# A change to a kernel

A Trainium2 kernel in Tile for eight cores. Each change is traced through the code before it is run; then its result is given, and at the end why.

## The inputs

From the reference program:

~~~python
kernel_name = 'mk_macaron_d1_jaxref_r2_50e679'
~~~

The reference program's inputs, by name, type and shape, before any split over the cores:

~~~text
L0_attn_x: bfloat16 [4, 4096, 512]
L0_attn_qkv_w: bfloat16 [1536, 512]
L0_attn_qkv_b: bfloat16 [1536]
L0_attn_rpb: bfloat16 [16, 25]
L0_attn_proj_w: bfloat16 [512, 512]
L0_attn_proj_b: bfloat16 [512]
L0_ffn_weight: bfloat16 [512, 512]
L0_ffn_bias: bfloat16 [512]
~~~

## The kernel

This version passes the check below.

~~~python
import concourse.bass as bass
from concourse import mybir
from concourse.libnrt import PhysicalAddress, get_dma_mask_from_physical, logical_to_physical_core_id
from concourse.masks import make_identity
A = mybir.AluOpType
F32 = mybir.dt.float32
BF = mybir.dt.bfloat16
I16 = mybir.dt.int16
ET = mybir.EngineType
ACT = mybir.ActivationFunctionType
AX = mybir.AxisListType.X
NTOK = 16384
OWN = 2048
HALO = 6
LOC = OWN + 2 * HALO
QH = 52
QP = 2 * QH
NB = 10
KPAD = 2092
QPAD = NB * 2 * QP
SCALE = 32 ** -0.5
EPS = 1e-5
def input_shard_spec():
    return {}
def kernel(tc, ins, outs):
    nc = tc.nc
    xin = ins["L0_attn_x"].rearrange("b l d -> (b l) d")
    wqkv, bqkv = ins["L0_attn_qkv_w"], ins["L0_attn_qkv_b"]
    rpb, wp, bp = ins["L0_attn_rpb"], ins["L0_attn_proj_w"], ins["L0_attn_proj_b"]
    wf, bf = ins["L0_ffn_weight"], ins["L0_ffn_bias"]
    out = outs[0].rearrange("b l d -> (b l) d")
    pid = nc.partition_id()
    import contextlib
    with contextlib.ExitStack() as es:
        ec = es.enter_context
        const = ec(tc.sbuf_pool(name="const", bufs=1))
        big = ec(tc.sbuf_pool(name="big", bufs=1))
        wk = ec(tc.sbuf_pool(name="wk", bufs=2))
        sm = ec(tc.sbuf_pool(name="sm", bufs=4))
        cp = ec(tc.sbuf_pool(name="cp", bufs=2))
        xld = ec(tc.sbuf_pool(name="xld", bufs=4))
        pmm = ec(tc.psum_pool(name="pmm", bufs=2))
        ptr = ec(tc.psum_pool(name="ptr", bufs=2))
        psS = ec(tc.psum_pool(name="psS", bufs=2))
        pso = ec(tc.psum_pool(name="pso", bufs=2))
        def perm_view(ap):
            return ap.rearrange("p (b j) -> p j b", b=16)
        def jb(ap):
            return ap.rearrange("p (j b) -> p j b", b=16)
        gath = nc.dram_tensor("gath", [7, 8, 256, 512], BF)
        wfn = cp.tile([128, 4, 512], BF, name="wn")
        for rt in range(4):
            nc.sync.dma_start(out=wfn[:, rt, :], in_=wf[:, :].rearrange("(b j) i -> j b i", j=32)[8 * rt:8 * rt + 8])
        xcur = {}
        def load_x(g):
            t = xld.tile([128, 2, 512], BF, name="xs")
            nc.sync.dma_start(out=t[:], in_=xin[bass.ds(pid * OWN + 256 * g, 256), :].rearrange("(t p) d -> p t d", p=128))
            xcur[g] = t
        load_x(0)
        xh = big.tile([12, 512], BF, name="xh")
        nc.sync.dma_start(out=xh[0:6, :], in_=xin[bass.ds((pid + 7) % 8 * OWN + (OWN - 6), 6), :])
        nc.sync.dma_start(out=xh[6:12, :], in_=xin[bass.ds((pid + 1) % 8 * OWN, 6), :])
        load_x(1)
        wqn = {}
        def load_wq(c):
            t = cp.tile([128, 4, 512], BF, name="wn")
            nc.scalar.dma_start(out=t[:], in_=wqkv[512 * c:512 * c + 512, :].rearrange("(t p) d -> p t d", p=128))
            wqn[c] = t
        load_wq(0)
        bq = const.tile([128, 12], BF, name="bq")
        nc.scalar.dma_start(out=bq[:], in_=bqkv[:].rearrange("(t p) -> p t", p=128))
        rp = const.tile([16, 25], BF, name="rp")
        nc.scalar.dma_start(out=rp[:], in_=rpb[:, :])
        brow = const.tile([128, 2, 512], BF, name="brow")
        nc.scalar.dma_start(out=brow[:, 0, :], in_=bf[:].unsqueeze(0).broadcast_to([128, 512]))
        nc.scalar.dma_start(out=brow[:, 1, :], in_=bp[:].unsqueeze(0).broadcast_to([128, 512]))
        ident = const.tile([128, 128], BF, name="ident")
        make_identity(nc, ident[:])
        mhalf = const.tile([128, 1], F32, name="mhalf")
        nc.vector.memset(mhalf[:], -0.5)
        bqf = const.tile([128, 12], F32, name="bqf")
        nc.vector.tensor_copy(bqf[:], bq[:])
        hb = const.tile([128, 512], BF, name="hb")
        nc.gpsimd.tensor_scalar(jb(hb[:]), perm_view(brow[:, 0, :]), 0.5, None, A.mult)
        xnT = big.tile([128, 4, KPAD], BF, name="xnT")
        QT = big.tile([128, 4, QPAD], BF, name="QT")
        KT = big.tile([128, 4, KPAD], BF, name="KT")
        aT = QT
        x1 = big.tile([128, 16, 512], BF, name="x1")
        x1h = big.tile([128, 512], BF, name="x1h")
        nc.gpsimd.memset(xnT[:, :, LOC:KPAD], 0.0)
        nc.gpsimd.memset(QT[:, :, OWN:QPAD], 0.0)
        nc.gpsimd.memset(KT[:, :, LOC:KPAD], 0.0)
        NV = 3
        vbuf = []
        for i in range(NV):
            vb = big.tile([128, 16, 33], BF, name=f"vb{i}")
            nc.gpsimd.memset(vb[:, :, 32:33], 1.0)
            vbuf.append(vb)
        NE = 6
        ebuf = []
        en = [0]
        for i in range(NE):
            eb = big.tile([128, 428], BF, name=f"eb{i}")
            nc.gpsimd.memset(eb[:, 416:428], 1.0)
            ebuf.append(eb)
        N = 128
        scr = [nc.dram_tensor(f"scr{k}", [16, 64, N], BF) for k in range(2)]
        er = const.tile([16, 2, N], BF, name="er")
        nc.vector.memset(er[:], 0.0)
        exr = const.tile([16, 25], BF, name="exr")
        nc.scalar.activation(exr[:], rp[:], ACT.Exp)
        rev = const.tile([16, 25], BF, name="rev")
        for idx in range(25):
            nc.gpsimd.tensor_copy(rev[:, 24 - idx:25 - idx], exr[:, idx:idx + 1])
        nc.gpsimd.tensor_copy(er[:, 0, 0:1], rev[:, 18:19])
        nc.gpsimd.tensor_copy(er[:, 0, N - 12:N], rev[:, 6:18])
        nc.gpsimd.tensor_copy(er[:, 1, 0:7], rev[:, 18:25])
        nc.gpsimd.tensor_copy(er[:, 1, N - 18:N], rev[:, 0:18])
        for k in range(2):
            nc.scalar.dma_start(out=scr[k][:, :, :], in_=er[:, k, :].unsqueeze(1).broadcast_to([16, 64, N]))
        tmid = big.tile([128, 4, 4, QH], BF, name="tmid")
        tfull = big.tile([128, 4, 4, 6], BF, name="tfull")
        tfirst = big.tile([128, 4, 4, QH], BF, name="tfirst")
        tlast = big.tile([128, 4, 4, QH], BF, name="tlast")
        def toep(s, i0, n, j):
            flat = s[:, :, :].rearrange("h a n -> h (a n)")
            v = flat[:, 0:64 * (N - 1)].rearrange("h (p m) -> p h m", m=N - 1)
            return v[:, :, i0:i0 + n].rearrange("p (r j) m -> p r j m", j=4)[:, :, j, :]
        for j in range(4):
            for half in range(2):
                nc.sync.dma_start(out=tmid[64 * half:64 * half + 64, j, :, :], in_=toep(scr[0], 0, QH, j))
                nc.sync.dma_start(out=tfull[64 * half:64 * half + 64, j, :, :], in_=toep(scr[1], 14 * half, 6, j))
        pm = const.tile([128, 1], F32, name="pm")
        nc.gpsimd.memset(pm[:], 1.0)
        def keep(p0, lo, hi):
            nc.gpsimd.affine_select(out=pm[p0:p0 + 64, :], in_=pm[p0:p0 + 64, :], pattern=[[0, 1]], compare_op=A.is_ge,
                                    fill=0.0, base=-lo, channel_multiplier=1)
            nc.gpsimd.affine_select(out=pm[p0:p0 + 64, :], in_=pm[p0:p0 + 64, :], pattern=[[0, 1]], compare_op=A.is_ge,
                                    fill=0.0, base=hi, channel_multiplier=-1)
        keep(0, 6, 18)
        keep(64, 13, 25)
        var = big.tile([128, 2, 16, 6], BF, name="var")
        nc.vector.tensor_scalar(var[:, 0, :, :], tfull[:].rearrange("p j r i -> p (j r) i"), pm[:, 0:1], None, A.mult)
        for half, i0 in ((0, 0), (1, 14)):
            nc.vector.tensor_copy(var[64 * half:64 * half + 64, 1, :, :],
                                  tmid[64 * half:64 * half + 64].rearrange("p j r i -> p (j r) i")[:, :, i0:i0 + 6])
        sel = big.tile([128, 16, 6], BF, name="sel")
        nc.sync.dma_start(out=sel[0:64, :, :], in_=var[0:64, bass.ds(pid % 2, 1), :, :].rearrange("p o c i -> p (o c) i"))
        nc.sync.dma_start(out=sel[64:128, :, :], in_=var[64:128, bass.ds((pid + 1) % 2, 1), :, :].rearrange("p o c i -> p (o c) i"))
        nc.gpsimd.tensor_copy(tfirst[:], tmid[:])
        nc.gpsimd.tensor_copy(tlast[:], tmid[:])
        nc.gpsimd.tensor_copy(tfirst[0:64].rearrange("p j r i -> p (j r) i")[:, :, 0:6], sel[0:64, :, :])
        nc.gpsimd.tensor_copy(tlast[64:128].rearrange("p j r i -> p (j r) i")[:, :, 14:20], sel[64:128, :, :])
        def quant(st, y, P, G, rstd=None, post=1.0):
            ab = wk.tile([128, 2, 512], BF, name=f"ab{st}")
            yv = y[0:P, 0:G, :]
            nc.vector.tensor_scalar(ab[0:P, 0:G, :].bitcast(I16), yv.bitcast(I16), 0x7fff, None, A.bitwise_and)
            yield
            t = wk.tile([128, 2, 256], BF, name=f"tree{st}")
            nc.vector.tensor_tensor(t[0:P, 0:G, :], ab[0:P, 0:G, 0:256], ab[0:P, 0:G, 256:512], A.max)
            n = 128
            while n >= 16:
                nc.vector.tensor_tensor(t[0:P, 0:G, 0:n], t[0:P, 0:G, 0:n], t[0:P, 0:G, n:2 * n], A.max)
                n //= 2
            yield
            am = t[0:P, 0:G, 0:16]
            a = sm.tile([128, 2, 16], F32, name="a")
            av = a[0:P, 0:G, :]
            nc.vector.tensor_scalar(av, am, 1.0 / 7.5, 1e-30, A.mult, A.max)
            rf = sm.tile([128, 2, 16], F32, name="rf")
            nc.vector.reciprocal(rf[0:P, 0:G, :], av)
            d = sm.tile([128, 2, 16], BF, name="d")
            nc.vector.tensor_copy(d[0:P, 0:G, :], rf[0:P, 0:G, :])
            sb = sm.tile([128, 2, 16], BF, name="sb")
            sbv = sb[0:P, 0:G, :]
            yield
            v = wk.tile([128, 2, 512], BF, name=f"v{st}")
            for g in range(G):
                nc.gpsimd.tensor_tensor(jb(v[0:P, g, :]), jb(y[0:P, g, :]),
                                        d[0:P, g, :].unsqueeze(1).broadcast_to([P, 32, 16]), A.mult)
            yield
            if rstd is not None:
                s = sm.tile([128, 2, 16], F32, name="s")
                nc.gpsimd.tensor_tensor(s[0:P, 0:G, :], am, rstd[0:P, 0:G].unsqueeze(2).broadcast_to([P, G, 16]), A.mult)
                nc.gpsimd.tensor_scalar(sbv, s[0:P, 0:G, :], 1e-30, None, A.max)
            else:
                nc.gpsimd.tensor_scalar(sbv, av, post, None, A.mult)
            vv = v[0:P, 0:G, :]
            Mv = ab[0:P, 0:G, :]
            nc.vector.tensor_scalar(Mv.bitcast(I16), vv.bitcast(I16), 0x7f80, 0x40, A.bitwise_and, A.bitwise_or)
            nc.vector.tensor_scalar(Mv, Mv, 1.5, 16.0, A.max, A.mult)
            yield
            nc.vector.tensor_tensor(vv, vv, Mv, A.add)
            nc.vector.tensor_tensor(vv, vv, Mv, A.subtract)
            yield
            xd = v
            for g in range(G):
                nc.vector.tensor_tensor(jb(xd[0:P, g, :]), jb(v[0:P, g, :]),
                                        sb[0:P, g, :].unsqueeze(1).broadcast_to([P, 32, 16]), A.mult)
            yield
            return xd
        def run(*gens):
            live = [g for g in gens if g is not None]
            while live:
                for g in list(live):
                    try:
                        next(g)
                    except StopIteration:
                        live.remove(g)
        wfT = const.tile([128, 4, 512], BF, name="wfT")
        wqT = const.tile([128, 4, 1536], BF, name="wqT")
        wpT = const.tile([128, 4, 512], BF, name="wpT")
        def prep_wf(g):
            y = wk.tile([128, 2, 512], BF, name="y0")
            for u in range(2):
                nc.scalar.copy(jb(y[:, u, :]), perm_view(wfn[:, 2 * g + u, :]))
            yield
            wd = yield from quant(0, y, 128, 2, None, post=0.5)
            for u in range(2):
                ps = ptr.tile([128, 4, 128], BF, name="tr")
                for k in range(4):
                    nc.tensor.transpose(ps[:, k, :], wd[:, u, 128 * k:128 * k + 128], ident[:])
                nc.scalar.copy(wfT[:, :, 128 * (2 * g + u):128 * (2 * g + u) + 128], ps[:])
                yield
        def prep_wq(c):
            if c:
                load_wq(c)
            for rt in range(4 * c, 4 * c + 4):
                src = wk.tile([128, 512], BF, name="wpm")
                (nc.gpsimd.tensor_copy if rt % 2 else nc.vector.tensor_copy)(jb(src[:]), perm_view(wqn[c][:, rt % 4, :]))
                ps = ptr.tile([128, 4, 128], BF, name="tr")
                for k in range(4):
                    nc.tensor.transpose(ps[:, k, :], src[:, 128 * k:128 * k + 128], ident[:])
                nc.scalar.copy(wqT[:, :, 128 * rt:128 * rt + 128], ps[:])
                yield
        bpe = const.tile([128, 512], BF, name="bpe")
        def prep_wp():
            wpn = cp.tile([128, 4, 512], BF, name="wn")
            for rt in range(4):
                nc.scalar.dma_start(out=wpn[:, rt, :], in_=wp[:, :].rearrange("(b j) i -> j b i", j=32)[8 * rt:8 * rt + 8])
            for rt in range(4):
                ps = ptr.tile([128, 4, 128], BF, name="tr")
                for k in range(4):
                    nc.tensor.transpose(ps[:, k, :], wpn[:, rt, 128 * k:128 * k + 128], ident[:])
                nc.scalar.copy(wpT[:, :, 128 * rt:128 * rt + 128], ps[:])
                yield
            bvb = wk.tile([128, 4, 128], BF, name="bvb")
            nc.gpsimd.tensor_copy(bvb[:], bq[:, 8:12].unsqueeze(2).broadcast_to([128, 4, 128]))
            ps = pmm.tile([128, 512], F32, name="mm")
            for k in range(4):
                nc.tensor.matmul(ps[:], lhsT=bvb[:, k, :], rhs=wpT[:, k, :], start=(k == 0), stop=(k == 3))
            nc.vector.tensor_tensor(jb(bpe[:]), jb(ps[:]), perm_view(brow[:, 1, :]), A.add)
            yield
        def rstd_from(vals, P, G, scale, eps):
            ve = sm.tile([128, 2], F32, name="ve")
            nc.gpsimd.tensor_scalar(ve[0:P, 0:G], vals, scale, eps, A.mult, A.add)
            rs = sm.tile([128, 2], F32, name="rs")
            nc.gpsimd.tensor_tensor(rs[0:P, 0:G], ve[0:P, 0:G], mhalf[0:P, 0:1].broadcast_to([P, G]), A.pow)
            return rs
        Q2 = 7.5 * 7.5
        def ffn_mm(st, xd, P, G):
            ps = ptr.tile([128, 4, 2, 128], BF, name="tr")
            for g in range(G):
                for k in range(4):
                    nc.tensor.transpose(ps[:, k, g, 0:P], xd[0:P, g, 128 * k:128 * k + 128], ident[0:P, 0:P])
            xT = wk.tile([128, 4, 2, 128], BF, name=f"xT{st}")
            nc.scalar.copy(xT[:, :, 0:G, 0:P], ps[:, :, 0:G, 0:P])
            yield
            for g in range(G):
                po = pmm.tile([128, 512], F32, name="mm")
                for k in range(4):
                    nc.tensor.matmul(po[0:P, :], lhsT=xT[:, k, g, 0:P], rhs=wfT[:, k, :], start=(k == 0), stop=(k == 3))
                yield g, po
        res = {}
        def A1(g):
            halo = g < 0
            P, G = (12, 1) if halo else (128, 2)
            def src(u):
                return xh[:, :] if halo else xcur[g][:, u, :]
            mv = sm.tile([128, 2, 2], F32, name="mv")
            y = wk.tile([128, 2, 512], BF, name="y0")
            nm = sm.tile([128, 2], F32, name="nm")
            for u in range(G):
                st = sm.tile([128, 6], F32, name="st")
                nc.vector.bn_stats(st[0:P, :], src(u))
                nc.vector.bn_aggr(mv[0:P, u, :], st[0:P, :])
            nc.vector.tensor_scalar(nm[0:P, 0:G], mv[0:P, 0:G, 0], -1.0, None, A.mult)
            yield
            for u in range(G):
                nc.scalar.activation(jb(y[0:P, u, :]), perm_view(src(u)), ACT.Identity, bias=nm[0:P, u:u + 1])
            rs = rstd_from(mv[0:P, 0:G, 1], P, G, Q2, Q2 * EPS)
            yield
            xd = yield from quant(0, y, P, G, rs)
            xb = wk.tile([128, 2, 512], BF, name="xb")
            for u in range(G):
                nc.gpsimd.tensor_tensor(jb(xb[0:P, u, :]), perm_view(src(u)), jb(hb[0:P, :]), A.add)
            res["A", g] = (xd, xb)
        def A2(g):
            halo = g < 0
            P, G = (12, 1) if halo else (128, 2)
            xd, xb = res.pop(("A", g))
            sums = sm.tile([128, 2], F32, name="sums")
            ssq = sm.tile([128, 2], F32, name="ssq")
            nm2 = sm.tile([128, 2], F32, name="nm2")
            dsts = [x1h[0:P, :]] if halo else [x1[:, 2 * g + u, :] for u in range(G)]
            for it in ffn_mm(0, xd, P, G):
                if it is None:
                    yield
                    continue
                u, po = it
                nc.vector.scalar_tensor_tensor(dsts[u], po[0:P, :], 1.0, xb[0:P, u, :], A.mult, A.add, accum_out=sums[0:P, u:u + 1])
                yield
            nc.vector.tensor_scalar(nm2[0:P, 0:G], sums[0:P, 0:G], -1.0 / 512, None, A.mult)
            for u in range(G):
                jk = wk.tile([128, 512], BF, name="jk")
                nc.scalar.activation(jk[0:P, :], dsts[u], ACT.Square, bias=nm2[0:P, u:u + 1], accum_out=ssq[0:P, u:u + 1])
            yield
            rs2 = rstd_from(ssq[0:P, 0:G], P, G, 1.0 / 512, EPS)
            yield
            xn = wk.tile([128, 2, 512], BF, name="xn")
            for u in range(G):
                nc.vector.tensor_scalar(xn[0:P, u, :], dsts[u], nm2[0:P, u:u + 1], rs2[0:P, u:u + 1], A.add, A.mult)
            yield
            ps = ptr.tile([128, 4, 2, 128], BF, name="tr")
            for u in range(G):
                for k in range(4):
                    nc.tensor.transpose(ps[:, k, u, 0:P], xn[0:P, u, 128 * k:128 * k + 128], ident[0:P, 0:P])
            if halo:
                nc.scalar.copy(xnT[:, :, 0:6], ps[:, :, 0, 0:6])
                nc.scalar.copy(xnT[:, :, OWN + 6:OWN + 12], ps[:, :, 0, 6:12])
            else:
                c = 6 + 256 * g
                nc.scalar.copy(xnT[:, :, c:c + 256], ps[:].rearrange("p k u t -> p k (u t)"))
                for u in range(G):
                    nc.gpsimd.tensor_tensor(dsts[u], dsts[u], bpe[:], A.add)
            yield
        def B(g):
            c0, n = 6 + 256 * g, 256
            for r2 in range(2):
                ps = pmm.tile([128, 2, 256], F32, name="mm")
                for rr in range(2):
                    r = 2 * r2 + rr
                    for k in range(4):
                        nc.tensor.matmul(ps[:, rr, :], lhsT=wqT[:, k, 128 * r:128 * r + 128], rhs=xnT[:, k, c0:c0 + n],
                                         start=(k == 0), stop=(k == 3))
                for rr in range(2):
                    r = 2 * r2 + rr
                    nc.scalar.activation(QT[:, r, c0 - 6:c0 - 6 + n], ps[:, rr, :], ACT.Identity, bias=bqf[:, r:r + 1])
                yield
                ps = pmm.tile([128, 2, 256], F32, name="mm")
                for rr in range(2):
                    r = 4 + 2 * r2 + rr
                    for k in range(4):
                        nc.tensor.matmul(ps[:, rr, :], lhsT=wqT[:, k, 128 * r:128 * r + 128], rhs=xnT[:, k, c0:c0 + n],
                                         start=(k == 0), stop=(k == 3))
                nc.scalar.copy(KT[:, 2 * r2:2 * r2 + 2, c0:c0 + n], ps[:])
                yield
        def Bhalo():
            ps = pmm.tile([128, 4, 2, 6], F32, name="mm")
            for r in range(4):
                for e, c0 in enumerate((0, OWN + 6)):
                    for k in range(4):
                        nc.tensor.matmul(ps[:, r, e, :], lhsT=wqT[:, k, 512 + 128 * r:512 + 128 * r + 128],
                                         rhs=xnT[:, k, c0:c0 + 6], start=(k == 0), stop=(k == 3))
            for e, c0 in enumerate((0, OWN + 6)):
                nc.scalar.copy(KT[:, :, c0:c0 + 6], ps[:, :, e, :])
            yield
        def C(b):
            Es = []
            vbs = []
            for pr in range(2):
                q0 = QP * (2 * b + pr)
                vb = vbuf[(2 * b + pr) % NV]
                ps = pmm.tile([128, 512], F32, name="mm")
                for k in range(4):
                    for half in range(2):
                        s0 = q0 + QH * half
                        nc.tensor.matmul(ps[64 * half:64 * half + 64, :], lhsT=xnT[:, k, s0:s0 + 64],
                                         rhs=wqT[:, k, 1024:1536], start=(k == 0), stop=(k == 3))
                nc.scalar.copy(vb[:, :, 0:32], ps[:].rearrange("p (h d) -> p h d", h=16))
                vbs.append(vb)
                yield
            for jp in range(2):
                sp = [psS.tile([128, 2, 4, QH], F32, name="S") for _ in range(2)]
                for pr in range(2):
                    for r in range(4):
                        for half in range(2):
                            s0 = QP * (2 * b + pr) + QH * half
                            for jj in range(2):
                                j = 2 * jp + jj
                                nc.tensor.matmul(sp[jj][64 * half:64 * half + 64, pr, r, :],
                                                 lhsT=KT[32 * j:32 * j + 32, r, s0:s0 + 64],
                                                 rhs=QT[32 * j:32 * j + 32, r, s0:s0 + QH], start=True, stop=True)
                yield
                for jj in range(2):
                    j = 2 * jp + jj
                    Ef = ebuf[en[0] % NE]
                    en[0] += 1
                    E = Ef[:, 0:416].rearrange("p (a r q) -> p a r q", a=2, r=4)
                    nc.scalar.activation(E, sp[jj][:], ACT.Exp, scale=SCALE)
                    if b in (0, NB - 1):
                        for pr in range(2):
                            tab = tfirst if (b == 0 and pr == 0) else (tlast if (b == NB - 1 and pr == 1) else tmid)
                            nc.vector.tensor_tensor(E[:, pr], E[:, pr], tab[:, j], A.mult)
                    else:
                        nc.vector.tensor_tensor(E, E, tmid[:, j].unsqueeze(1).broadcast_to([128, 2, 4, QH]), A.mult)
                    Es.append(Ef)
                    yield
            for pr in range(2):
                q0 = QP * (2 * b + pr)
                at = wk.tile([128, 16, 32], BF, name="at")
                for hf in range(2):
                    po = pso.tile([128, 8, 33], F32, name="po")
                    for hh in range(8):
                        h = 8 * hf + hh
                        j, r = h % 4, h // 4
                        for half in range(2):
                            e0 = QH * (4 * pr + r)
                            nc.tensor.matmul(po[64 * half:64 * half + 64, hh, :], lhsT=Es[j][64 * half:64 * half + 64, e0:e0 + 64],
                                             rhs=vbs[pr][64 * half:64 * half + 64, h, :], start=True, stop=True)
                    rc = sm.tile([128, 8], F32, name="rc")
                    nc.vector.reciprocal(rc[:], po[:, :, 32])
                    nc.vector.tensor_tensor(at[:, 8 * hf:8 * hf + 8, :], po[:, :, 0:32],
                                            rc[:].unsqueeze(2).broadcast_to([128, 8, 32]), A.mult)
                    yield
                ps2 = ptr.tile([128, 4, 128], BF, name="tr")
                for k in range(4):
                    nc.tensor.transpose(ps2[:, k, :], at[:, 4 * k:4 * k + 4, :].rearrange("p h d -> p (h d)"), ident[:])
                for half in range(2):
                    nc.scalar.copy(aT[:, :, q0 + QH * half:q0 + QH * half + QH], ps2[:, :, 64 * half:64 * half + QH])
                yield
        def D1(t2):
            G = 2
            sums = sm.tile([128, 2], F32, name="sums")
            ssq = sm.tile([128, 2], F32, name="ssq")
            nm2 = sm.tile([128, 2], F32, name="nm2")
            x2 = wk.tile([128, 2, 512], BF, name="x2")
            y = wk.tile([128, 2, 512], BF, name="y1")
            for g in range(G):
                t = 2 * t2 + g
                ps = pmm.tile([128, 512], F32, name="mm")
                for k in range(4):
                    nc.tensor.matmul(ps[:], lhsT=aT[:, k, 128 * t:128 * t + 128], rhs=wpT[:, k, :], start=(k == 0), stop=(k == 3))
                nc.vector.scalar_tensor_tensor(x2[:, g, :], ps[:], 1.0, x1[:, t, :], A.mult, A.add, accum_out=sums[:, g:g + 1])
                yield
            nc.vector.tensor_scalar(nm2[:, 0:G], sums[:, 0:G], -1.0 / 512, None, A.mult)
            for g in range(G):
                nc.vector.tensor_scalar(y[:, g, :], x2[:, g, :], nm2[:, g:g + 1], None, A.add)
                jk = wk.tile([128, 512], BF, name="jk")
                nc.scalar.activation(jk[:], x2[:, g, :], ACT.Square, bias=nm2[:, g:g + 1], accum_out=ssq[:, g:g + 1])
            yield
            rs = rstd_from(ssq[:, 0:G], 128, G, Q2 / 512, Q2 * EPS)
            xd = yield from quant(1, y, 128, G, rs)
            for g in range(G):
                nc.gpsimd.tensor_tensor(x2[:, g, :], x2[:, g, :], hb[:], A.add)
            res["D", t2] = (xd, x2)
        def D2(t2):
            xd, x2 = res.pop(("D", t2))
            mine = cp.tile([128, 2, 512], BF, name="mine")
            for it in ffn_mm(1, xd, 128, 2):
                if it is None:
                    yield
                    continue
                g, po = it
                nc.vector.tensor_tensor(mine[:, g, :].rearrange("p (b j) -> p j b", b=16), jb(po[:]), jb(x2[:, g, :]), A.add)
                yield
            to_rank0(t2, mine)
            yield
        def to_rank0(c, mine):
            for arm in tc.SwitchCoreId([ET.Pool, ET.SP]):
                rank, base = arm.logical % 8, arm.logical - arm.logical % 8
                pas = [PhysicalAddress.from_phys(logical_to_physical_core_id(base + r, arm.node_id_4), node_id=arm.node_id_4)
                       for r in range(8)]
                masks = [get_dma_mask_from_physical(p.phys, pas[0].phys) for p in pas]
                if rank:
                    cc.remote_dma(gath[rank - 1, c].rearrange("(t p) d -> p t d", p=128), mine[:], remote_sem=cc.sems[c],
                                  pid=pas[0].pnc, routing_id=pas[0].rid, dma_engine_mask=masks[rank])
                else:
                    if c == 0:
                        cc.wait_entry_barrier(synchronizes=[gath[:, :, :, :]])
                    nc.sync.dma_start(out=out[256 * c:256 * c + 256, :].rearrange("(t p) d -> p t d", p=128), in_=mine[:])
                    cc.wait_inc(cc.sems[c], sum(m.bit_count() for m in masks[1:]), acquire=[gath[:, :, :, :]])
                    for r in range(7):
                        nc.sync.dma_start(out=out[OWN * (r + 1) + 256 * c:OWN * (r + 1) + 256 * c + 256, :], in_=gath[r, c])
        def chain(*gens):
            for g in gens:
                yield from g
        run(prep_wf(0))
        run(prep_wf(1), prep_wq(0))
        run(A1(-1), prep_wq(1))
        run(A1(0), prep_wq(2))
        run(A2(-1))
        run(prep_wp())
        bwin = {0: [0], 1: [1], 2: [2], 3: [3], 4: [4, 5], 5: [6], 6: [7], 7: [8, 9]}
        cc = ec(tc.collective(replica_groups=[list(range(8))], shared_outs=[gath[:, :, :, :]], sems=8))
        for s in range(1, 13):
            if s + 1 < 8:
                load_x(s + 1)
            gens = []
            if 0 <= s - 6 < 8:
                gens.append(D2(s - 6))
            if 0 <= s - 5 < 8:
                gens.append(D1(s - 5))
            if 0 <= s - 3 < 8:
                gens.append(chain(*[C(b) for b in bwin[s - 3]]))
            if s == 2:
                run(Bhalo())
            if 0 <= s - 2 < 8:
                gens.append(B(s - 2))
            if 0 <= s - 1 < 8:
                gens.append(A2(s - 1))
            if s < 8:
                gens.append(A1(s))
            run(*gens)
        run(D2(7))
~~~

## The check

Each version is built for the chip and then run in the instruction-level simulator with its race detector on. The run must end, and the outputs must be finite and agree with the reference within bounds. A version can fail by a data race, a semaphore race, a deadlock, NaN or inf, wrong values, a read of memory that it has not written, or a refusal by the build. The simulator fills memory that was never written with NaN and refuses most reads of bytes that still belong to an earlier tile. Tile gives a tile its slot at its first write; tiles of one tag take their slots in the order in which the code first writes them, while other ready work may be reordered; a deadlock over slots is found when the kernel is built.

## Change 1, to the kernel above

~~~diff
--- before.py
+++ after.py
@@ -36,7 +36,8 @@
         const = ec(tc.sbuf_pool(name="const", bufs=1))
         big = ec(tc.sbuf_pool(name="big", bufs=1))
         wk = ec(tc.sbuf_pool(name="wk", bufs=2))
-        sm = ec(tc.sbuf_pool(name="sm", bufs=4))
+        wa = ec(tc.sbuf_pool(name="wa", bufs=3))
+        sm = ec(tc.sbuf_pool(name="sm", bufs=6))
         cp = ec(tc.sbuf_pool(name="cp", bufs=2))
         xld = ec(tc.sbuf_pool(name="xld", bufs=4))
         pmm = ec(tc.psum_pool(name="pmm", bufs=2))
@@ -61,6 +62,7 @@
         nc.sync.dma_start(out=xh[0:6, :], in_=xin[bass.ds((pid + 7) % 8 * OWN + (OWN - 6), 6), :])
         nc.sync.dma_start(out=xh[6:12, :], in_=xin[bass.ds((pid + 1) % 8 * OWN, 6), :])
         load_x(1)
+        load_x(2)
         wqn = {}
         def load_wq(c):
             t = cp.tile([128, 4, 512], BF, name="wn")
@@ -81,7 +83,6 @@
         bqf = const.tile([128, 12], F32, name="bqf")
         nc.vector.tensor_copy(bqf[:], bq[:])
         hb = const.tile([128, 512], BF, name="hb")
-        nc.gpsimd.tensor_scalar(jb(hb[:]), perm_view(brow[:, 0, :]), 0.5, None, A.mult)
         xnT = big.tile([128, 4, KPAD], BF, name="xnT")
         QT = big.tile([128, 4, QPAD], BF, name="QT")
         KT = big.tile([128, 4, KPAD], BF, name="KT")
@@ -104,67 +105,63 @@
             eb = big.tile([128, 428], BF, name=f"eb{i}")
             nc.gpsimd.memset(eb[:, 416:428], 1.0)
             ebuf.append(eb)
-        N = 128
-        scr = [nc.dram_tensor(f"scr{k}", [16, 64, N], BF) for k in range(2)]
-        er = const.tile([16, 2, N], BF, name="er")
-        nc.vector.memset(er[:], 0.0)
-        exr = const.tile([16, 25], BF, name="exr")
-        nc.scalar.activation(exr[:], rp[:], ACT.Exp)
-        rev = const.tile([16, 25], BF, name="rev")
-        for idx in range(25):
-            nc.gpsimd.tensor_copy(rev[:, 24 - idx:25 - idx], exr[:, idx:idx + 1])
-        nc.gpsimd.tensor_copy(er[:, 0, 0:1], rev[:, 18:19])
-        nc.gpsimd.tensor_copy(er[:, 0, N - 12:N], rev[:, 6:18])
-        nc.gpsimd.tensor_copy(er[:, 1, 0:7], rev[:, 18:25])
-        nc.gpsimd.tensor_copy(er[:, 1, N - 18:N], rev[:, 0:18])
-        for k in range(2):
-            nc.scalar.dma_start(out=scr[k][:, :, :], in_=er[:, k, :].unsqueeze(1).broadcast_to([16, 64, N]))
         tmid = big.tile([128, 4, 4, QH], BF, name="tmid")
         tfull = big.tile([128, 4, 4, 6], BF, name="tfull")
         tfirst = big.tile([128, 4, 4, QH], BF, name="tfirst")
         tlast = big.tile([128, 4, 4, QH], BF, name="tlast")
-        def toep(s, i0, n, j):
-            flat = s[:, :, :].rearrange("h a n -> h (a n)")
-            v = flat[:, 0:64 * (N - 1)].rearrange("h (p m) -> p h m", m=N - 1)
-            return v[:, :, i0:i0 + n].rearrange("p (r j) m -> p r j m", j=4)[:, :, j, :]
-        for j in range(4):
-            for half in range(2):
-                nc.sync.dma_start(out=tmid[64 * half:64 * half + 64, j, :, :], in_=toep(scr[0], 0, QH, j))
-                nc.sync.dma_start(out=tfull[64 * half:64 * half + 64, j, :, :], in_=toep(scr[1], 14 * half, 6, j))
-        pm = const.tile([128, 1], F32, name="pm")
-        nc.gpsimd.memset(pm[:], 1.0)
-        def keep(p0, lo, hi):
-            nc.gpsimd.affine_select(out=pm[p0:p0 + 64, :], in_=pm[p0:p0 + 64, :], pattern=[[0, 1]], compare_op=A.is_ge,
-                                    fill=0.0, base=-lo, channel_multiplier=1)
-            nc.gpsimd.affine_select(out=pm[p0:p0 + 64, :], in_=pm[p0:p0 + 64, :], pattern=[[0, 1]], compare_op=A.is_ge,
-                                    fill=0.0, base=hi, channel_multiplier=-1)
-        keep(0, 6, 18)
-        keep(64, 13, 25)
-        var = big.tile([128, 2, 16, 6], BF, name="var")
-        nc.vector.tensor_scalar(var[:, 0, :, :], tfull[:].rearrange("p j r i -> p (j r) i"), pm[:, 0:1], None, A.mult)
-        for half, i0 in ((0, 0), (1, 14)):
-            nc.vector.tensor_copy(var[64 * half:64 * half + 64, 1, :, :],
-                                  tmid[64 * half:64 * half + 64].rearrange("p j r i -> p (j r) i")[:, :, i0:i0 + 6])
-        sel = big.tile([128, 16, 6], BF, name="sel")
-        nc.sync.dma_start(out=sel[0:64, :, :], in_=var[0:64, bass.ds(pid % 2, 1), :, :].rearrange("p o c i -> p (o c) i"))
-        nc.sync.dma_start(out=sel[64:128, :, :], in_=var[64:128, bass.ds((pid + 1) % 2, 1), :, :].rearrange("p o c i -> p (o c) i"))
-        nc.gpsimd.tensor_copy(tfirst[:], tmid[:])
-        nc.gpsimd.tensor_copy(tlast[:], tmid[:])
-        nc.gpsimd.tensor_copy(tfirst[0:64].rearrange("p j r i -> p (j r) i")[:, :, 0:6], sel[0:64, :, :])
-        nc.gpsimd.tensor_copy(tlast[64:128].rearrange("p j r i -> p (j r) i")[:, :, 14:20], sel[64:128, :, :])
-        def quant(st, y, P, G, rstd=None, post=1.0):
-            ab = wk.tile([128, 2, 512], BF, name=f"ab{st}")
+        def tables():
+            N = 128
+            scr = [nc.dram_tensor(f"scr{k}", [16, 64, N], BF) for k in range(2)]
+            er = const.tile([16, 2, N], BF, name="er")
+            nc.vector.memset(er[:], 0.0)
+            exr = const.tile([16, 25], BF, name="exr")
+            nc.scalar.activation(exr[:], rp[:], ACT.Exp)
+            rev = const.tile([16, 25], BF, name="rev")
+            for idx in range(25):
+                nc.gpsimd.tensor_copy(rev[:, 24 - idx:25 - idx], exr[:, idx:idx + 1])
+            nc.gpsimd.tensor_copy(er[:, 0, 0:1], rev[:, 18:19])
+            nc.gpsimd.tensor_copy(er[:, 0, N - 12:N], rev[:, 6:18])
+            nc.gpsimd.tensor_copy(er[:, 1, 0:7], rev[:, 18:25])
+            nc.gpsimd.tensor_copy(er[:, 1, N - 18:N], rev[:, 0:18])
+            for k in range(2):
+                nc.scalar.dma_start(out=scr[k][:, :, :], in_=er[:, k, :].unsqueeze(1).broadcast_to([16, 64, N]))
+            def toep(s, i0, n, j):
+                flat = s[:, :, :].rearrange("h a n -> h (a n)")
+                v = flat[:, 0:64 * (N - 1)].rearrange("h (p m) -> p h m", m=N - 1)
+                return v[:, :, i0:i0 + n].rearrange("p (r j) m -> p r j m", j=4)[:, :, j, :]
+            for j in range(4):
+                for half in range(2):
+                    nc.sync.dma_start(out=tmid[64 * half:64 * half + 64, j, :, :], in_=toep(scr[0], 0, QH, j))
+                    nc.sync.dma_start(out=tfull[64 * half:64 * half + 64, j, :, :], in_=toep(scr[1], 14 * half, 6, j))
+            pm = const.tile([128, 1], F32, name="pm")
+            nc.gpsimd.memset(pm[:], 1.0)
+            def keep(p0, lo, hi):
+                nc.gpsimd.affine_select(out=pm[p0:p0 + 64, :], in_=pm[p0:p0 + 64, :], pattern=[[0, 1]], compare_op=A.is_ge,
+                                        fill=0.0, base=-lo, channel_multiplier=1)
+                nc.gpsimd.affine_select(out=pm[p0:p0 + 64, :], in_=pm[p0:p0 + 64, :], pattern=[[0, 1]], compare_op=A.is_ge,
+                                        fill=0.0, base=hi, channel_multiplier=-1)
+            keep(0, 6, 18)
+            keep(64, 13, 25)
+            var = big.tile([128, 2, 16, 6], BF, name="var")
+            nc.vector.tensor_scalar(var[:, 0, :, :], tfull[:].rearrange("p j r i -> p (j r) i"), pm[:, 0:1], None, A.mult)
+            for half, i0 in ((0, 0), (1, 14)):
+                nc.vector.tensor_copy(var[64 * half:64 * half + 64, 1, :, :],
+                                      tmid[64 * half:64 * half + 64].rearrange("p j r i -> p (j r) i")[:, :, i0:i0 + 6])
+            sel = big.tile([128, 16, 6], BF, name="sel")
+            nc.sync.dma_start(out=sel[0:64, :, :], in_=var[0:64, bass.ds(pid % 2, 1), :, :].rearrange("p o c i -> p (o c) i"))
+            nc.sync.dma_start(out=sel[64:128, :, :], in_=var[64:128, bass.ds((pid + 1) % 2, 1), :, :].rearrange("p o c i -> p (o c) i"))
+            nc.gpsimd.tensor_copy(tfirst[:], tmid[:])
+            nc.gpsimd.tensor_copy(tlast[:], tmid[:])
+            nc.gpsimd.tensor_copy(tfirst[0:64].rearrange("p j r i -> p (j r) i")[:, :, 0:6], sel[0:64, :, :])
+            nc.gpsimd.tensor_copy(tlast[64:128].rearrange("p j r i -> p (j r) i")[:, :, 14:20], sel[64:128, :, :])
+        def quant(st, y, P, G, rstd=None, post=1.0, veng=None):
+            veng = veng or nc.gpsimd
+            ab = (wk if st else wa).tile([128, 2, 512], BF, name=f"ab{st}")
             yv = y[0:P, 0:G, :]
-            nc.vector.tensor_scalar(ab[0:P, 0:G, :].bitcast(I16), yv.bitcast(I16), 0x7fff, None, A.bitwise_and)
-            yield
-            t = wk.tile([128, 2, 256], BF, name=f"tree{st}")
-            nc.vector.tensor_tensor(t[0:P, 0:G, :], ab[0:P, 0:G, 0:256], ab[0:P, 0:G, 256:512], A.max)
-            n = 128
-            while n >= 16:
-                nc.vector.tensor_tensor(t[0:P, 0:G, 0:n], t[0:P, 0:G, 0:n], t[0:P, 0:G, n:2 * n], A.max)
-                n //= 2
-            yield
-            am = t[0:P, 0:G, 0:16]
+            amt = sm.tile([128, 2, 16], F32, name="am")
+            am = amt[0:P, 0:G, :]
+            nc.vector.tensor_reduce(am, yv.rearrange("p g (j b) -> p g b j", b=16), AX, A.max, apply_absolute_value=True)
+            yield
             a = sm.tile([128, 2, 16], F32, name="a")
             av = a[0:P, 0:G, :]
             nc.vector.tensor_scalar(av, am, 1.0 / 7.5, 1e-30, A.mult, A.max)
@@ -175,9 +172,9 @@
             sb = sm.tile([128, 2, 16], BF, name="sb")
             sbv = sb[0:P, 0:G, :]
             yield
-            v = wk.tile([128, 2, 512], BF, name=f"v{st}")
-            for g in range(G):
-                nc.gpsimd.tensor_tensor(jb(v[0:P, g, :]), jb(y[0:P, g, :]),
+            v = (wk if st else wa).tile([128, 2, 512], BF, name=f"v{st}")
+            for g in range(G):
+                veng.tensor_tensor(jb(v[0:P, g, :]), jb(y[0:P, g, :]),
                                         d[0:P, g, :].unsqueeze(1).broadcast_to([P, 32, 16]), A.mult)
             yield
             if rstd is not None:
@@ -212,11 +209,11 @@
         wqT = const.tile([128, 4, 1536], BF, name="wqT")
         wpT = const.tile([128, 4, 512], BF, name="wpT")
         def prep_wf(g):
-            y = wk.tile([128, 2, 512], BF, name="y0")
+            y = wk.tile([128, 2, 512], BF, name="y1")
             for u in range(2):
                 nc.scalar.copy(jb(y[:, u, :]), perm_view(wfn[:, 2 * g + u, :]))
             yield
-            wd = yield from quant(0, y, 128, 2, None, post=0.5)
+            wd = yield from quant(1, y, 128, 2, None, post=0.5, veng=nc.gpsimd if g else nc.vector)
             for u in range(2):
                 ps = ptr.tile([128, 4, 128], BF, name="tr")
                 for k in range(4):
@@ -228,7 +225,7 @@
                 load_wq(c)
             for rt in range(4 * c, 4 * c + 4):
                 src = wk.tile([128, 512], BF, name="wpm")
-                (nc.gpsimd.tensor_copy if rt % 2 else nc.vector.tensor_copy)(jb(src[:]), perm_view(wqn[c][:, rt % 4, :]))
+                nc.scalar.copy(jb(src[:]), perm_view(wqn[c][:, rt % 4, :]))
                 ps = ptr.tile([128, 4, 128], BF, name="tr")
                 for k in range(4):
                     nc.tensor.transpose(ps[:, k, :], src[:, 128 * k:128 * k + 128], ident[:])
@@ -273,13 +270,13 @@
                     nc.tensor.matmul(po[0:P, :], lhsT=xT[:, k, g, 0:P], rhs=wfT[:, k, :], start=(k == 0), stop=(k == 3))
                 yield g, po
         res = {}
-        def A1(g):
+        def A1(g, veng=None):
             halo = g < 0
             P, G = (12, 1) if halo else (128, 2)
             def src(u):
                 return xh[:, :] if halo else xcur[g][:, u, :]
             mv = sm.tile([128, 2, 2], F32, name="mv")
-            y = wk.tile([128, 2, 512], BF, name="y0")
+            y = wa.tile([128, 2, 512], BF, name="y0")
             nm = sm.tile([128, 2], F32, name="nm")
             for u in range(G):
                 st = sm.tile([128, 6], F32, name="st")
@@ -291,8 +288,8 @@
                 nc.scalar.activation(jb(y[0:P, u, :]), perm_view(src(u)), ACT.Identity, bias=nm[0:P, u:u + 1])
             rs = rstd_from(mv[0:P, 0:G, 1], P, G, Q2, Q2 * EPS)
             yield
-            xd = yield from quant(0, y, P, G, rs)
-            xb = wk.tile([128, 2, 512], BF, name="xb")
+            xd = yield from quant(0, y, P, G, rs, veng=veng)
+            xb = wa.tile([128, 2, 512], BF, name="xb")
             for u in range(G):
                 nc.gpsimd.tensor_tensor(jb(xb[0:P, u, :]), perm_view(src(u)), jb(hb[0:P, :]), A.add)
             res["A", g] = (xd, xb)
@@ -430,7 +427,7 @@
                 for half in range(2):
                     nc.scalar.copy(aT[:, :, q0 + QH * half:q0 + QH * half + QH], ps2[:, :, 64 * half:64 * half + QH])
                 yield
-        def D1(t2):
+        def D1(t2, veng=None):
             G = 2
             sums = sm.tile([128, 2], F32, name="sums")
             ssq = sm.tile([128, 2], F32, name="ssq")
@@ -451,7 +448,7 @@
                 nc.scalar.activation(jk[:], x2[:, g, :], ACT.Square, bias=nm2[:, g:g + 1], accum_out=ssq[:, g:g + 1])
             yield
             rs = rstd_from(ssq[:, 0:G], 128, G, Q2 / 512, Q2 * EPS)
-            xd = yield from quant(1, y, 128, G, rs)
+            xd = yield from quant(1, y, 128, G, rs, veng=veng)
             for g in range(G):
                 nc.gpsimd.tensor_tensor(x2[:, g, :], x2[:, g, :], hb[:], A.add)
             res["D", t2] = (xd, x2)
@@ -486,31 +483,34 @@
         def chain(*gens):
             for g in gens:
                 yield from g
-        run(prep_wf(0))
-        run(prep_wf(1), prep_wq(0))
-        run(A1(-1), prep_wq(1))
-        run(A1(0), prep_wq(2))
+        run(prep_wf(0), prep_wf(1), A1(0, nc.vector), prep_wq(0))
+        nc.gpsimd.tensor_scalar(jb(hb[:]), perm_view(brow[:, 0, :]), 0.5, None, A.mult)
+        run(A1(1), A1(-1), prep_wq(1), prep_wq(2))
+        tables()
+        run(A2(0), A1(2), prep_wp())
         run(A2(-1))
-        run(prep_wp())
         bwin = {0: [0], 1: [1], 2: [2], 3: [3], 4: [4, 5], 5: [6], 6: [7], 7: [8, 9]}
         cc = ec(tc.collective(replica_groups=[list(range(8))], shared_outs=[gath[:, :, :, :]], sems=8))
-        for s in range(1, 13):
+        for s in range(2, 13):
             if s + 1 < 8:
                 load_x(s + 1)
             gens = []
-            if 0 <= s - 6 < 8:
+            if s == 12:
+                gens += [D2(6), D2(7)]
+            elif s >= 6:
                 gens.append(D2(s - 6))
-            if 0 <= s - 5 < 8:
+            if s == 11:
+                gens += [D1(6, nc.vector), D1(7)]
+            elif 5 <= s < 11:
                 gens.append(D1(s - 5))
-            if 0 <= s - 3 < 8:
+            if 3 <= s < 11:
                 gens.append(chain(*[C(b) for b in bwin[s - 3]]))
             if s == 2:
                 run(Bhalo())
-            if 0 <= s - 2 < 8:
+            if s < 10:
                 gens.append(B(s - 2))
-            if 0 <= s - 1 < 8:
+            if s < 9:
                 gens.append(A2(s - 1))
-            if s < 8:
-                gens.append(A1(s))
+            if s < 7:
+                gens.append(A1(s + 1))
             run(*gens)
-        run(D2(7))
~~~

### Trace

1. Hunks in order. (a) Pools: new `wa` (bufs=3), and `sm` goes from 4 to 6. (b) `load_x(2)` is added early, on tag `xs`, 4 slots. (c) The gpsimd write of `hb` is removed from the set-up. (d) The table set-up moves into `tables()`. (e) `quant` drops the abs-and-tree maximum for a `tensor_reduce` into `amt` (F32, `sm`), takes `veng`, and places `ab0` and `v0` in `wa`. (f) `prep_wf` uses `y1` and stage 1. (g) `prep_wq` copies on ScalarE. (h) `A1` takes `veng`, with `y0` and `xb` in `wa`. (i) `D1` takes `veng`. (j) The driver is reordered: A1(0) is in the first run, then the `hb` write, then A1(1), A1(-1) and the weights, then `tables()`, A2(0), A1(2), `prep_wp`, A2(-1), and a loop from s=2.

2. Space. `const` is about 25.5 KiB. `big` is about 81 KiB (xnT and KT 16736 bytes each, QT 16640, x1 16384, the rest small). `wk` has about 18 KiB of tags twice, 36 KiB. `wa` is 4 tags x 2 KiB x 3 = 24 KiB. `cp` is 12 KiB, `xld` 8 KiB, and `sm` about 10 KiB. The sum is near 197 KiB, against the roughly 208 KiB usable that the Trainium skill states on its SBUF page. The margin exceeds 5 KiB.

3. `xs` slots: groups 0, 1 and 2 fill three of four, and `load_x(3)` comes at s=2. At s=3 group 4 reuses group 0's slot, whose last reader is A1(0)'s `xb`, traced long before. No cycle.

4. `quant` arithmetic. The old tree folded 512 columns down to 16, so entry b is the maximum over columns congruent to b mod 16. The new view `"p g (j b) -> p g b j"` with b=16 reduces j over the same set, with the absolute value applied. The output shape is [P, G, 16], which matches `am`. The reduction is a maximum written to F32, so no low-precision accumulation is involved. The operands are in SBUF on VectorE. `ab` is now first written through `Mv.bitcast(I16)` over all of `[0:P, 0:G, :]`, and then read as `Mv`. The write comes first.

5. `prep_wf` twice in one run: `y1`, `ab1` and `v1` each have two slots and two users. Both generators then write separate column ranges of `wfT`: 0 to 255 and 256 to 511. These are all written before A2(0) in the third run.

6. The `wn` tag has two slots. `wfn` is tile 1 and wq0 tile 2. In run 2, prep_wq(1) loads tile 3 into the slot of `wfn`, whose readers are the scalar copies of run 1. prep_wq(2) loads tile 4 into the slot of wq0, whose readers are also run 1 scalar copies. `wpn` is tile 5 and follows wq1's readers. Each load waits only on earlier work, so no deadlock arises here.

7. A1(0) in the first run: what does it read? It runs through `xd = yield from quant(0, y, P, G, rs, veng=veng)`. `xh` is not involved, and `xcur[0]` was loaded. `mhalf` was written at set-up. After `quant` it issues `nc.gpsimd.tensor_tensor(jb(xb[0:P, u, :]), perm_view(src(u)), jb(hb[0:P, :]), A.add)` for u = 0 and 1, over all 512 columns of `hb`.

8. Who writes `hb` before that? At set-up there is now only `hb = const.tile([128, 512], BF, name="hb")`. The one write stands in the driver, after `run(prep_wf(0), prep_wf(1), A1(0, nc.vector), prep_wq(0))`. Could A1(0) still be suspended at that line? `run` loops `while live:` until every generator raises `StopIteration`, and A1's tail after `quant` sits before its `StopIteration`. So both `xb` additions are traced before the `hb` write.

9. Can scheduling repair the order? Dependencies come from access history in traced order. The later `tensor_scalar` is a write after the read and has to follow it. Both are also on the Pool queue. So the additions read `hb` with no writer, on every schedule. The tile has not even had its first write, and the simulator fills unwritten memory with NaN. Were the read let through, NaN would go through `xb` into `x1` and `xnT`.

10. `bpe` in the third run. A2(0) yields once after the transposes, twice for the two groups, and once each after the squares, `rs2` and `xn`, so it reads `bpe` in round 7. `prep_wp` writes it in round 5, after four transposing rounds. The write precedes the read.

11. `wa` across stages. The order is A1(0), A1(1), A1(-1), A1(2). The fourth `v0` takes A1(0)'s slot, released by A2(0)'s transposes in round 1 of run 3. The fourth `xb` takes the slot released by A2(0) in rounds 2 and 3. These A2 steps need nothing from A1(2). At s=2, A1(3) takes the `v0` and `xb` slots of A1(-1), read by A2(-1). No cycle.

12. `tables()` is traced before s=3, where C(0) first reads `tfirst` and `tmid`. Its operands are `rp`, loaded at set-up, and its own tiles, so moving it leaves the writes ahead of the reads.

13. The tail. At s=11, D2(5), D1(6) and D1(7) use `x2` with two slots. D1(7)'s tile needs D2(5) to finish with x2(5), and D2(5) depends on neither D1. D1(7) reads aT columns 1792 to 2047, written by C(8) and C(9) at s=10. At s=12, D2(6) and D2(7) use semaphores 6 and 7 separately, and their `mine` tiles have two slots.

14. Weighing. Nothing else found fails. The read of `hb` in A1(0) before its only write is certain on every schedule and is met early, on all eight cores. The forecast is a read of never-written memory. The NaN that would follow, or a build complaint about the same tile, are lesser alternatives.

Verdict before the run: it reads memory that it has not written, or goes out of bounds (chance of passing: 2 in 100).

### Result

The version deadlocked.

~~~text
concourse.bass_interp.DeadlockException: Deadlock detected!
Tile x2_9231 (needed by I-9238, InstTensorScalarPtr from kernel.py::442) is waiting for a slot of tag 'x2' (without tag= or offset=, a tile's tag is its name) of pool 'wk' (bufs=2); all of that tag's slots are held by x2_7731, x2_9220.
Tile mm_9257 (needed by I-9258, InstMatmult from kernel.py::270) is waiting for a slot of tag 'mm' (without tag= or offset=, a tile's tag is its name) of pool 'pmm' (bufs=2); all of that tag's slots are held by mm_9233, mm_9251.
If the tiles on a line above must be live at the same time, raise bufs= for their tag or give some of them another tag.
Core 0, ins I-9259, InstMatmult from kernel.py::270 deadlocked waiting for instruction I-9258, InstMatmult from kernel.py::270 to start in instruction I-9259
Core 0, ins I-9260, InstMatmult from kernel.py::270 deadlocked waiting for instruction I-9259, InstMatmult from kernel.py::270 to start in instruction I-9260
Core 0, ins I-9262, InstTensorTensor from kernel.py::463 deadlocked waiting for instruction I-9261, InstMatmult from kernel.py::270 to complete in instruction I-9262
Core 0, ins I-9270, InstTensorScalarPtr from kernel.py::444 deadlocked waiting for instruction I-9238, InstTensorScalarPtr from kernel.py::442 to complete in instruction I-9270
Core 0, ins I-9270, InstTensorScalarPtr from kernel.py::444 deadlocked waiting for instruction I-9256, InstTensorScalarPtr from kernel.py::442 to complete in instruction I-9270
Core 0, ins I-9271, InstTensorScalarPtr from kernel.py::446 deadlocked waiting for instruction I-9238, InstTensorScalarPtr from kernel.py::442 to complete in instruction I-9271
Core 0, ins I-9271, InstTensorScalarPtr from kernel.py::446 deadlocked waiting for instruction I-9270, InstTensorScalarPtr from kernel.py::444 to complete in instruction I-9271
[cut]
~~~

## Trying a fix

At s=11 `D2(5)`, `D1(6)` and `D1(7)` interleave while `x2` has two slots. x2_7731 is group 5's and x2_9220 is `D1(6)`'s, so I-9238 (line 442), `D1(7)`'s first write, waits for `D2(5)`'s last read, I-9262 (line 463). That read needs I-9258 (line 270) in mm_9257. Both `mm` slots are held by `D1(7)`: mm_9233 until I-9238 reads it, mm_9251 until I-9256 does, behind I-9238. `gens += [D1(6, nc.vector), D1(7)]` closes this cycle. The rest is cut. Three groups are live, so `x2` needs three slots; pool `wa` has them, while a third `mm` slot would cost a PSUM bank. Step 8 holds too: the build stopped before `A1(0)`'s read of unwritten `hb` could show, so that write moves ahead of the first run.

~~~diff
--- before.py
+++ after.py
@@ -433,5 +433,5 @@
             ssq = sm.tile([128, 2], F32, name="ssq")
             nm2 = sm.tile([128, 2], F32, name="nm2")
-            x2 = wk.tile([128, 2, 512], BF, name="x2")
+            x2 = wa.tile([128, 2, 512], BF, name="x2")
             y = wk.tile([128, 2, 512], BF, name="y1")
             for g in range(G):
@@ -484,6 +484,6 @@
             for g in gens:
                 yield from g
+        nc.gpsimd.tensor_scalar(jb(hb[:]), perm_view(brow[:, 0, :]), 0.5, None, A.mult)
         run(prep_wf(0), prep_wf(1), A1(0, nc.vector), prep_wq(0))
-        nc.gpsimd.tensor_scalar(jb(hb[:]), perm_view(brow[:, 0, :]), 0.5, None, A.mult)
         run(A1(1), A1(-1), prep_wq(1), prep_wq(2))
         tables()
~~~

With three `x2` slots I-9238 no longer waits for `D2(5)`, so both `mm` slots drain. The third `v1` user waits only for `D2(5)`'s transposes, which need no `mm` slot. The move adds three slots of 2 KiB and frees two, a net 2 KiB, within the margin of about 11 KiB in step 2. `hb` is written from the loaded `brow` before any reader. The main risk is another fault hidden behind the build's stop, such as the new reduction's view. Chance of passing: 87 in 100.

The patched version passed the check.

The pass confirms that the slot cycle is gone and that, with both hunks in, every read that the simulator checks finds written memory; the patched version was not run on a chip. Neither hunk was tested alone. The patch cures the slot fault for the check by adding room, not order. It gives up 2 KiB of SBUF and the later place of the `hb` write. Running `D2(5)` to its end before `D1(7)` starts would also break the cycle, at the cost of their overlap.

## Why change 1 failed

Two rules decide the case. Tiles of one tag are first written in code order, as the check states, and a slot comes back only after every access of its tile, which is how Tile releases tiles. The starting kernel ran at most one D1 per step, so the group whose `x2` slot it took had finished D2 in the step before.

The second fault has its own rule: a dependency that Tile adds follows the traced order, so Tile does not make a read traced before the only write of its tile wait for it. The set-up write of `hb` had protected `A1` before the change.

On a third slot, group 7 takes the `x2` slot of group 4, which was finished at s=10.

On a chip. The build stops while the instructions are being ordered, so no program exists and nothing reaches a chip.

The trace in hindsight. Step 13 went wrong at "and D2(5) depends on neither D1". Only `x2` was examined. `po = pmm.tile([128, 512], F32, name="mm")` in `ffn_mm` shares two slots with D1's `ps`, and a list of the `mm` tiles round by round shows the wait.

Step 14's "Nothing else found fails" and its ranking fall with it: a slot deadlock stops the build, before any unwritten read can be simulated.

Step 2 overstates `sm`: with each tile padded to 32 bytes its tags come to 928 bytes, or under 6 KiB over six slots, not about 10 KiB. The error leaves more room, not less.

Steps 7 to 9 hold as code, but the fault that they found was never run alone: the first version stopped too early for it, and the patched version has the `hb` write ahead of the first run.

To carry over. When a change runs two instances of a stage in one step beside the stage that frees their buffer, list every shared tag's first writes round by round, PSUM tags included. A consumer that frees one tag's slot may itself need a slot of another tag that the waiting producer holds.
